# A change to a kernel

A Trainium2 kernel in Tile. Each change is traced through the code before it is run; then its result is given, and at the end why.

## The inputs

From the reference program:

~~~python
kernel_name = 'mk_adj_preln_d4_adj_512_9f3484'
~~~

The reference program's inputs, by name, type and shape:

~~~text
x: float32 [3327, 512]
adj: int32 [3327, 3327]
L0_gnn_W: float32 [8, 512, 64]
L0_gnn_a1: float32 [8, 64]
L0_gnn_a2: float32 [8, 64]
L1_gnn_W: float32 [512, 512]
L1_gnn_a_l: float32 [4, 128]
L1_gnn_a_r: float32 [4, 128]
L2_gnn_W: float32 [512, 512]
L2_gnn_a: float32 [1, 8, 128]
L3_gnn_W_self: float32 [512, 512]
L3_gnn_b_self: float32 [512]
L3_gnn_W_nb: float32 [512, 512]
L3_gnn_b_nb: float32 [512]
L3_gnn_W_comb: float32 [1024, 512]
L3_gnn_b_comb: float32 [512]
~~~

## The kernel

This version passes the check below. Parts that the changes do not touch are left out, as marked.

~~~python
from contextlib import ExitStack
import concourse.bass as bass
import concourse.tile as tile
from concourse import mybir
from concourse.masks import make_identity
from concourse._compat import with_exitstack
F32 = mybir.dt.float32
BF16 = mybir.dt.bfloat16
I32 = mybir.dt.int32
U32 = mybir.dt.uint32
FP8 = mybir.dt.float8e4
F32R = mybir.dt.float32r
AF = mybir.ActivationFunctionType
ALU = mybir.AluOpType
AX = mybir.AxisListType
PSUM = bass.MemoryType.PSUM
DRAM = bass.MemoryType.DRAM
P = 128
EPS = 1e-5
SLOPE = 0.2
S_MIN = 1e-35
BIG = 2.0 ** 30
S2_MAX = 30.0
S_CLIP = 40.0
GP_ON_DVE = [(5, 12, 19), tuple(range(18, 26)), (4, 9, 14, 19, 24)]
KIND = "bssvv"
@with_exitstack
def tile_gnn(ctx: ExitStack, tc: tile.TileContext, x, adj, W0, a01, W1, al, ar, W2, a2,
             Ws, bs, Wn, bn, Wc, bc, out):
    nc = tc.nc
    N, D = x.shape
    NT = (N + P - 1) // P
    KC = D // P
    main = ctx.enter_context(ExitStack())
    def pn(t):
        return min(P, N - t * P)
    PER = 4
    chunks = [(t, min(PER, NT - t)) for t in range(0, NT, PER)]
    where = {t0 + k: (c, k) for c, (t0, n) in enumerate(chunks) for k in range(n)}
    JG = [(0, 6), (6, 6), (12, 6), (18, 4), (22, 4)]
    JM = max(n for _, n in JG)
    jwhere = {j0 + i: (g, i) for g, (j0, n) in enumerate(JG) for i in range(n)}
    heads = [8, 4, 8]
    WMAX = PER * P
    const = main.enter_context(tc.tile_pool(name="const", bufs=1))
    dram = main.enter_context(tc.tile_pool(name="scratch", bufs=1, space=DRAM))
    ps = main.enter_context(tc.tile_pool(name="ps", bufs=2, space=PSUM))
    accs = main.enter_context(tc.tile_pool(name="accs", bufs=4, space=PSUM))
    ident = const.tile([P, P], F32, name="ident")
    make_identity(nc, ident)
    identb = const.tile([P, P], BF16, name="identb")
    nc.vector.tensor_copy(identb, ident)
    negI = const.tile([P, P], F32, name="negI")
    nc.vector.tensor_scalar(negI, ident, -1.0, None, op0=ALU.mult)
    ones_row = const.tile([16, P], F32, name="ones_row")
    nc.vector.memset(ones_row, 1.0)
    neghalf = const.tile([P, 1], F32, name="neghalf")
    nc.vector.memset(neghalf, -0.5)
    deg2 = const.tile([P, NT], F32, name="deg2")
    nc.vector.memset(deg2, 2.0)
    rdeg2 = const.tile([P, NT], F32, name="rdeg2")
    bias = const.tile([P, D], F32, name="bias")
    dg1 = const.tile([P, NT, P], FP8, name="dg1")
    flagf = const.tile([1, 1], F32, name="flagf")
    nc.vector.memset(flagf, 0.0)
    A_BUFS = [7, 6, 8]
    xs = [x] + [[dram.tile([n * P, D], F32, name=f"x{l}_{c}") for c, (_, n) in enumerate(chunks)]
                for l in range(1, 4)]
    maskd = [[dram.tile([P, nt, nj, P], FP8, name=f"mask_{c}_{g}") for g, (_, nj) in enumerate(JG)]
             for c, (_, nt) in enumerate(chunks)]
    s1d = [[dram.tile([H, nt, P], F32, name=f"s1_{l}_{c}") for c, (_, nt) in enumerate(chunks)]
           for l, H in enumerate(heads)]
    def dims(l):
        H = heads[l]
        DA = D // H + 1
        AO = -(-(3 * DA + 1) // 8) * 8 if l != 1 else 3 * DA + 1
        return H, DA, AO, 2 * AO
    abd = []
    for l in range(3):
        H, DA, AO, HW = dims(l)
        if l == 1:
            abd.append([dram.tile([H, 2, P, nj, AO], BF16, name=f"ab{l}_{g}") if KIND[g] == "b" else
                        dram.tile([H, 2, P, nj, 2 * DA], F32, name=f"ab{l}_{g}") for g, (_, nj) in enumerate(JG)])
        else:
            abd.append([dram.tile([H, P, nj, HW], BF16, name=f"ab{l}_{g}") for g, (_, nj) in enumerate(JG)])
    y1d = [dram.tile([n * P, D], F32, name=f"y1_{c}") for c, (_, n) in enumerate(chunks)]
    y2d = [dram.tile([P, nj, 2, D], F32, name=f"y2_{g}") for g, (_, nj) in enumerate(JG)]
    Xd = [dram.tile([D, D], F32, name=f"X{i}") for i in range(2)]
    def x_rows(l, t):
        if l == 0:
            return x[t * P:t * P + pn(t), :]
        c, k = where[t]
        return xs[l][c][k * P:k * P + pn(t), :]
    mk = main.enter_context(tc.tile_pool(name="mk", bufs=6))
    work = main.enter_context(ExitStack())
    pre = work.enter_context(tc.tile_pool(name="pre", bufs=2))
    def transposed(src, pool, name, bufs=2, behind=None):
        tp = ps.tile([P, KC, P], F32, name="tp", bufs=2)
        for k in range(KC):
            tr = nc.tensor.transpose(tp[:, k, :], src[:, k * P:(k + 1) * P], ident)
            if k == 0 and behind:
                after(tr, behind)
        dst = pool.tile([P, KC, P], F32, name=name, bufs=bufs)
        copied.append(nc.scalar.copy(dst, tp).ins.name)
        return dst
    def after(inst, name):
        tc.add_manual_dep(inst.ins, name, mybir.DependencyInfo(mybir.DependencyClass.NoSync,
                                                               mybir.DependencyReason.SCHED_ONLY))
    def move(eng, to, src, n):
        m = n - n % 16
        ld = eng.dma_start(to[:m], src[:m])
        return [ld] if m == n else [ld, eng.dma_start(to[m:n], src[m:n])]
# ... lines 113 to 117 left out
    WW = D // 2 + 8
    def load_comb(i):
        wc = pre.tile([P, KC, 2 * WW], F32, name="w")
        wc = wc[:, :, :D]
        ld = nc.sync.dma_start(wc, Wc[i * D:(i + 1) * D, :].rearrange("(c p) o -> p c o", p=P))
        after(ld, stored["gate"])
        return wc
    class Fusion:
        def __init__(self, i, wc):
            self.i, self.wc, self.w = i, wc, {}
            self.w_src, self.b_src = ((Ws, bs), (Wn, bn))[i]
        def load(self, k, behind):
            self.w[k] = pre.tile([P, D], F32, name="xt")
            after(nc.gpsimd.dma_start(self.w[k], self.w_src[k * P:(k + 1) * P, :]), behind)
        def block(self, k, behind):
            w = self.w.pop(k)
            wT = transposed(w, pre, "hT", 2, behind)
            pw = ps.tile([P, D], F32, name="mm")
            for m in range(KC):
                nc.tensor.matmul(pw, wT[:, m, :], self.wc[:, m, :], start=(m == 0), stop=(m == KC - 1))
            nc.scalar.copy(w, pw)
            nc.gpsimd.dma_start(Xd[self.i][k * P:(k + 1) * P, :], w)
        def load_biases(self):
            if self.i == 0:
                after(nc.gpsimd.dma_start(bias, bc.partition_broadcast(P)), stored["gate"])
            self.b = pre.tile([P, KC], F32, name="bv", bufs=1)
            with nc.allow_non_contiguous_dma(reason="512 values"):
                after(nc.gpsimd.dma_start(self.b, self.b_src.rearrange("(c p) -> p c", p=P)), stored["gate"])
        def biases(self, behind):
            pb = ps.tile([P, D], F32, name="mm")
            for m in range(KC):
                mm = nc.tensor.matmul(pb, self.b[:, m:m + 1].to_broadcast([P, P]), self.wc[:, m, :],
                                      start=(m == 0), stop=(m == KC - 1))
                if m == 0:
                    after(mm, behind)
            nc.vector.tensor_add(bias, bias, pb)
    def mask_steps(pool, t, g):
# ... lines 155 to 159 left out
        def load():
            at = q["at"] = pool.tile([P, JM * P], BF16, name="at", bufs=4)
            if n < P:
                nc.vector.memset(at, 0.0)
            elif w < nj * P:
                nc.vector.memset(at[:, w:nj * P], 0.0)
            ld = nc.gpsimd.dma_start(at[:n, :w], adj[t * P:t * P + n, j0 * P:j0 * P + w])
            after(ld, gone[-1] if gone else stored[NT - 1] if c else relus[-3])
        def turn():
            at = q["at"]
            if c == 0:
                tp = q["tp"] = ps.tile([P, 8, P], BF16, name="tp", bufs=2)
                for j in range(nj):
                    nc.tensor.transpose(tp[:, j, :], at[:, j * P:(j + 1) * P], identb)
                compare()
            else:
                tp = q["tp"] = mp.tile([P, JM, P], BF16, name="tr", bufs=5)
                tr = nc.sync.dma_start(tp[:, :nj], at[:, :nj * P], transpose=True)
                after(tr, gone[-1] if gone else stored[NT - 1])
        def compare():
            tp = q["tp"]
            st = masks0[g][:, k] if c == 0 else pool.tile([P, JM, P], FP8, name="st", bufs=4)[:, :nj]
# ... lines 182 to 184 left out
            if j0 <= t < j0 + nj:
                d = pool.tile([P, P], BF16, name="d", bufs=1)
# ... lines 187 to 193 left out
        def store():
            nc.sync.dma_start(maskd[c][g][:, k], q["st"])
            hooks.done += 1
        return (load, turn) if c == 0 else (load, lambda: None, turn, lambda: None, compare, store)
    def mask_view(c, g):
        nt, nj = chunks[c][1], JG[g][1]
        m = mk.tile([P, PER * JM * P], FP8, name="m")
        return m[:, :nt * nj * P].rearrange("p (k j i) -> p k j i", k=nt, j=nj)
# ... lines 202 to 215 left out
    def set_loops(loops, behind=None):
        for to, d in loops:
            cp = nc.gpsimd.tensor_copy(to, d)
            if behind:
                after(cp, behind)
    class Layer:
        pass
    DH = D // 8
    a_srcs = [a01, (al, ar), (a2[0, :, :DH], a2[0, :, DH:])]
    def open_layer(l):
        L = Layer()
        L.l = l
        L.to_store = []
        if l == 3:
            L.w = []
            for i in range(2):
                w = pre.tile([P, KC, 2 * WW], F32, name="w")[:, :, :D]
# ... lines 233 to 235 left out
        H = heads[l]
        DK = D // H
        H2 = H // 2
        w = pre.tile([P, KC, 2 * WW], F32, name="w")[:, :, :2 * (D // 2 + H)]
        L.w = w.rearrange("p c (f o) -> p c f o", f=2)
        av = []
        for i in range(2):
            av.append(pre.tile([P, 2, H2, DK], F32, name="h"))
# ... lines 244 to 247 left out
        for k in range(KC):
            for f in range(2):
# ... lines 250 to 253 left out
                else:
                    W = (W1, W2)[l - 1]
# ... lines 256 to 258 left out
        def fold(i, k):
            pr = pre.tile([P, 2, H2, DK], F32, name="e" if l or i else "AB", bufs=1)
            m = (nc.gpsimd if l == 0 and i else nc.vector).tensor_mul(
                pr, L.w[:, k, :, :D // 2].rearrange("p f (g o) -> p f g o", g=H2), av[i])
            if gone or i:
                after(m, gone[-1] if gone else relus[1])
            nc.vector.tensor_reduce(L.w[:, k, :, D // 2 + i * H2:D // 2 + (i + 1) * H2], pr, AX.X, ALU.add)
        hooks.small = [lambda i=i, k=k: fold(i, k) for k in range(KC) for i in range(2)]
        L.ks2 = pre.tile([P, NT, H], F32, name="ks2")
        L.ns2 = pre.tile([P, NT, H], F32, name="ns2")
        L.s12 = pre.tile([P, 2, NT, H], F32, name="s12", bufs=1)
        nc.vector.memset(L.s12, 0.0)
        return L
    def norm(xt, pool, behind=None):
        st = pre.tile([P, 6], F32, name="st", bufs=4)
        bn = nc.vector.bn_stats(st, xt)
        if behind:
            after(bn, behind)
        mv = pre.tile([P, 4], F32, name="mv", bufs=4)
        stats.append(nc.vector.bn_aggr(mv[:, 0:2], st).ins.name)
        nc.gpsimd.tensor_scalar(mv[:, 2:3], mv[:, 1:2], EPS, None, op0=ALU.add)
        nc.gpsimd.tensor_tensor(mv[:, 2:3], mv[:, 2:3], neghalf, ALU.pow)
        nc.gpsimd.tensor_scalar(mv[:, 3:4], mv[:, 0:1], mv[:, 2:3], -1.0, op0=ALU.mult, op1=ALU.mult)
        return mv
    def normed(xt, mv, pool, behind=None):
        h = pool.tile([P, D], F32, name="h", bufs=2)
        act = nc.scalar.activation(h, xt, AF.Relu, bias=mv[:, 3:4], scale=mv[:, 2:3])
        if behind:
            after(act, behind)
        relus.append(act.ins.name)
        return h
    def high(v):
        b = v.bitcast(BF16)
        names = "abcd"[:len(v.shape) - 1]
        return b.rearrange(f"p {' '.join(names[:-1])} ({names[-1]} two) -> p {' '.join(names)} two", two=2)[..., 1]
    def pieces(L, t, AB, pool, first, behind=None):
        l = L.l
        g, jj = jwhere[t]
        H, DA, AO, HW = dims(l)
        o, two = (t % 2, 2) if first else (0, 1)
        if o == 0:
            L.pt = pool.tile([P, H, 2, two, AO] if l == 1 else [P, H, two, HW], BF16, name="pt", bufs=3 if first else 2)
        pt = L.pt
        def dst(s, a):
            if l == 1:
                return pt[:, :, a, o, s * DA:(s + 1) * DA]
            return pt[:, :, o, a * AO + s * DA:a * AO + (s + 1) * DA]
        r = pool.tile([P, 2, H, DA], F32, name="r", bufs=2 if first else 1)
# ... lines 307 to 331 left out
    def products(L, pws, hT, o, e):
        for f, pw in enumerate(pws):
            for k in range(KC):
                mm = nc.tensor.matmul(pw[:, o:e], hT[:, k, :], L.w[:, k, f, o:e], start=(k == 0), stop=(k == KC - 1))
                if o and k == 0:
                    after(mm, L.mm)
                L.mm = mm.ins.name
    def projected(L, t, hT, first, pws=None):
        l, n = L.l, pn(t)
        H, DA, AO, HW = dims(l)
        H2 = H // 2
        full = D // 2 + H
        if pws:
            products(L, pws, hT, D // 2, full)
        else:
            pws = [(accs if first else ps).tile([P, full], F32, name="acc" if first else "mm") for f in range(2)]
            products(L, pws, hT, 0, D // 2 if first and t < 2 else full)
            if first and t < 2:
                return pws
        for f, pw in enumerate(pws):
            nc.vector.tensor_scalar(L.s12[:n, :, t, f * H2:(f + 1) * H2],
                                    pw[:n, D // 2:].rearrange("p (i h) -> p i h", i=2), -S_CLIP, S_CLIP,
                                    op0=ALU.max, op1=ALU.min)
        return pws
    def scaled(L, t, pws, pool, first, behind=None):
        H, DA, AO, HW = dims(L.l)
        DK, H2 = DA - 1, H // 2
        s2 = L.s12[:, 1, t, :]
        AB = pool.tile([P, 2, H, DA], F32, name="AB", bufs=2 if first else 1)
        ex = nc.scalar.activation(AB[:, 0, :, DK], s2, AF.Exp)
        if behind:
            after(ex, behind)
        ex = nc.scalar.activation(AB[:, 1, :, DK], s2, AF.Exp, scale=SLOPE)
        if behind:
            after(ex, behind)
        for f in range(2):
            hs = slice(f * H2, (f + 1) * H2)
            nc.vector.tensor_mul(AB[:, :, hs, :DK],
                                 pws[f][:, None, :D // 2].rearrange("p a (h d) -> p a h d", h=H2).to_broadcast([P, 2, H2, DK]),
                                 AB[:, :, hs, DK:DA].to_broadcast([P, 2, H2, DK]))
        return AB
    def parts(L, t, AB, pool, first, behind=None):
        l = L.l
        g, jj = jwhere[t]
        H, DA, AO, HW = dims(l)
        H2 = H // 2
        if l == 1 and KIND[g] != "b":
            for f in range(2):
                hs = slice(f * H2, (f + 1) * H2)
                pt = pool.tile([P, H2, 2, 2, DA], F32R, name="pt", bufs=2)
                v = pt.rearrange("p h a s d -> p s a h d")
                cp = nc.scalar.copy(v[:, 0], AB[:, :, hs])
                if behind:
                    after(cp, behind)
                nc.vector.tensor_sub(v[:, 1], AB[:, :, hs], v[:, 0].bitcast(F32))
                L.to_store.append((abd[l][g][hs, :, :, jj, :].rearrange("h a p w -> p h a w"),
                                   pt.rearrange("p h a s d -> p h a (s d)").bitcast(F32)))
        else:
            pieces(L, t, AB, pool, first, behind)
        if t == JG[g][0] + JG[g][1] - 1:
            js = slice(JG[g][0], t + 1)
            nc.vector.tensor_scalar(L.ks2[:, js], L.s12[:, 1, js, :], BIG, None, op0=ALU.mult)
            nc.vector.tensor_scalar(L.ns2[:, js], L.s12[:, 1, js, :], -1.0, None, op0=ALU.mult)
    def project_last(L, t, hT, i, behind=None):
        n = pn(t)
        c, kk = where[t]
        g, jj = jwhere[t]
        pw = ps.tile([P, D], F32, name="mm")
        for k in range(KC):
            mm = nc.tensor.matmul(pw, hT[:, k, :], L.w[i][:, k, :], start=(k == 0), stop=(k == KC - 1))
            if k == 0 and behind:
                after(mm, behind)
        L.mm = mm.ins.name
        if i == 0:
            def add():
                y = pre.tile([P, D], F32, name="AB", bufs=1)
                sm = nc.vector.tensor_add(y, pw, bias)
                if behind:
                    after(sm, stats[-chunks[-1][1]])
                move(nc.sync, y1d[c][kk * P:kk * P + n, :], y, n)
            if behind:
                return add
            add()
        else:
            pt = pre.tile([P, 2, D], F32R, name="pt")
            nc.scalar.copy(pt[:, 0], pw)
            nc.vector.tensor_sub(pt[:, 1], pw, pt[:, 0].bitcast(F32))
            nc.sync.dma_start(y2d[g][:, jj], pt.bitcast(F32))
    def send_s1(L, t, pool, first):
        c, k = where[t]
        t0, nt = chunks[c]
        if k + 1 < nt:
            return
        H = heads[L.l]
        tps = ps.tile([PER * H, P], F32, name="mm" if first else "tp", bufs=2)
        nc.tensor.transpose(tps[:nt * H], L.s12[:, 0, t0:t0 + nt, :].rearrange("p t h -> p (t h)"), ident)
        s1t = pool.tile([PER * 8, P], F32, name="s1t", bufs=2)
        nc.scalar.copy(s1t[:nt * H], tps[:nt * H])
        (nc.sync if first else nc.gpsimd).dma_start(s1d[L.l][c].rearrange("h t p -> t h p"), s1t[:nt * H])
    def node_stages(L, t, get_x, pool, first=False):
        q = {}
        late = L.l == 3 and t >= NT - 4
        def behind():
            return gone[-1] if gone else None
        def statistics():
            q["mv"] = norm(q["x"], pool, relus[-2] if first and t > 1 else behind())
        def relu():
            q["h"] = normed(q["x"], q["mv"], pool, copied[-1] if t == NT - 1 and not first else behind())
        def turn():
            b = L.mm if t == NT - 1 and not first else behind()
            q["hT"] = transposed(q["h"], mp, "A", A_BUFS[2], b) if late else transposed(q["h"], pool, "hT", 2, b)
        def own():
            if late:
                left.append(lambda: project_last(L, t, q["hT"], 0, gone[-1]))
            else:
                project_last(L, t, q["hT"], 0)
        def send():
            for to, pt in L.to_store:
                nc.sync.dma_start(to, pt)
            L.to_store = []
            send_s1(L, t, pool, first)
        if first:
            stages = [lambda: (q.update(x=get_x()), statistics(), relu(), get_x(7 if t else 2)), turn,
                      lambda: parts(L, t, scaled(L, t, projected(L, t, q["hT"], first, q.get("pws")), pool, first), pool,
                                    first), send]
            if t > 1:
                stages.insert(2, lambda: None)
            if t == 0:
                stages.insert(2, lambda: q.update(pws=projected(L, t, q["hT"], first)))
            elif t == 1:
                stages[1] = lambda: (turn(), q.update(pws=projected(L, t, q["hT"], first)))
            return stages
        stages = [lambda: q.update(x=get_x()), statistics, relu, turn]
        if L.l == 3:
            return stages + [lambda: project_last(L, t, q["hT"], 1), own]
        return stages + [lambda: q.update(pw=projected(L, t, q["hT"], first)),
                         lambda: q.update(AB=scaled(L, t, q["pw"], pool, first, behind())),
                         lambda: parts(L, t, q["AB"], pool, first, behind()), send]
    def close_terms(L):
        l = L.l
        H = heads[l]
        s2v = L.s12[:, 1].rearrange("p t h -> p h t")
        ex = pre.tile([P, 2 * H], F32, name="ex", bufs=1)
        nc.vector.tensor_reduce(ex[:, :H], s2v, AX.X, ALU.max)
        nc.vector.tensor_reduce(ex[:, H:], s2v, AX.X, ALU.min)
        nc.vector.tensor_scalar(ex[:, H:], ex[:, H:], -1.0, None, op0=ALU.mult)
        tp = ps.tile([2 * H, P], F32, name="tp", bufs=2)
        nc.tensor.transpose(tp, ex, ident)
        m = pre.tile([16, 1], F32, name="mx", bufs=1)
        nc.vector.tensor_reduce(m[:2 * H], tp, AX.X, ALU.max)
        dgm = pre.tile([16, 16], F32, name="dgm", bufs=1)
        nc.vector.tensor_scalar(dgm[:2 * H, :2 * H], ident[:2 * H, :2 * H], m[:2 * H], None, op0=ALU.mult)
        pM = ps.tile([P, 2 * H], F32, name="mm")
        nc.tensor.matmul(pM, ones_row[:2 * H, :], dgm[:2 * H, :2 * H], start=True, stop=True)
        M = pre.tile([P, 2 * H], F32, name="M", bufs=1)
        nc.vector.tensor_copy(M, pM)
        fl = pre.tile([1, 1], F32, name="fl", bufs=1)
        nc.vector.tensor_reduce(fl, M[0:1, :], AX.X, ALU.max)
        nc.vector.tensor_scalar(fl, fl, S2_MAX, None, op0=ALU.is_gt)
        nc.vector.tensor_max(flagf, flagf, fl)
        L.c = pre.tile([P, NT, 2, H], F32, name="cpm")
        Mb = M[:, None, :H].to_broadcast([P, NT, H])
        s1v = L.s12[:, 0]
        uv = pre.tile([P, D], F32, name="e", bufs=1)
        u, v = [uv[:, o:o + NT * H].rearrange("p (t h) -> p t h", h=H) for o in (0, D // 2)]
        nc.vector.tensor_scalar(u, Mb, SLOPE, None, op0=ALU.mult)
        nc.vector.tensor_scalar(v, s1v, 1.0 - SLOPE, None, op0=ALU.mult)
        nc.vector.tensor_sub(L.c[:, :, 0, :], v, u)
        nc.vector.scalar_tensor_tensor(L.c[:, :, 0, :], Mb, -1.0, L.c[:, :, 0, :], op0=ALU.mult, op1=ALU.min)
        nc.vector.tensor_add(v, v, Mb)
        nc.vector.tensor_max(v, v, u)
        nc.vector.tensor_scalar(L.c[:, :, 1, :], v, -1.0, None, op0=ALU.mult)
        nc.scalar.activation(L.c, L.c, AF.Exp)
    class Hooks:
        def __init__(self):
            self.masks, self.tiles, self.flying, self.small, self.done = [], [], [], [], 0
        def run(self, every, n, masks=1, steps=1):
            for st in list(self.flying):
                for _ in range(min(steps, len(st))):
                    st.pop(0)()
                if not st:
                    self.flying.remove(st)
            if self.small:
                self.small.pop(0)()
            if self.tiles and n % every == 0:
                st = self.tiles.pop(0)
                st.pop(0)()
                self.flying.append(st)
            for _ in range(masks):
                if self.masks:
                    self.masks.pop(0)()
        def drain(self):
            while self.tiles or self.flying:
                self.run(1, 0, 0)
    def real(a, g, ks, th):
        nj = JG[g][1]
        k0, k1 = ks[0], ks[-1] + 1
        t = mp.tile([P, 2, nj, P], F32R, name="ts" if KIND[g] == "s" else "tv", bufs=3 if KIND[g] == "s" else 2)
        (nc.scalar.copy if KIND[g] == "s" else nc.vector.tensor_copy)(t[:, :k1 - k0, :nj], th[a][g][:, k0:k1])
        return t
    ahead = {}
    early = {}
    def pieces_tile(L, pool, g):
        nj = JG[g][1]
        HW = dims(L.l)[3]
        if L.l == 0 and nj == 4 and gone:
            tl = mp.tile([P, nj * HW], BF16, name="abx", bufs=4)
        else:
            tl = pool.tile([P, JM * HW], BF16, name="ab", bufs=6 if L.l == 0 else 7)
        return tl[:, :nj * HW].rearrange("p (j w) -> p j w", j=nj)
    def matrices(L, nt, h, g, s1v, mask, pt, gt):
        l = L.l
        j0, nj = JG[g]
        gv, pv = [t[:, :nt * nj * P].rearrange("p (k j i) -> p k j i", k=nt, j=nj) for t in (gt, pt)]
        gu, pu = [t[:, :nt * nj * P].bitcast(U32) for t in (gt, pt)]
        mu = mask.rearrange("p k j i -> p (k j i)").bitcast(U32)
        def compare(jj):
            j = j0 + jj
            if j in GP_ON_DVE[l]:
                nc.vector.tensor_scalar(gv[:, :, jj, :], s1v, L.ns2[:, j, h:h + 1], 2.0,
                                        op0=ALU.is_gt, op1=ALU.mult, saturate=False)
            else:
                nc.scalar.activation(gv[:, :, jj, :], s1v, AF.Relu, bias=L.ks2[:, j, h:h + 1], scale=BIG,
                                     saturate=False)
        def split():
            nc.vector.tensor_tensor(pu, gu, mu, ALU.bitwise_and)
            if l != 1:
                nc.vector.tensor_tensor(gu, pu, mu, ALU.bitwise_xor)
        return pv, gv, (pu, mu), [lambda jj=jj: compare(jj) for jj in range(nj)] + [split]
    def score_rows(l, t0, nt, h):
        s1b = rp.tile([P, WMAX], F32, name="s1b", bufs=2)
        v = s1b[:, :nt * P].rearrange("p (k i) -> p k i", k=nt)
        nc.sync.dma_start(v, s1d[l][where[t0][0]][h].partition_broadcast(P))
        return v
    def attention(L, hooks, open_next, close):
        l = L.l
        H, DA, AO, HW = dims(l)
        DK = DA - 1
        masks = mask_tiles(0, l == 1) if l else masks0
        for c, (t0, nt) in enumerate(chunks):
            last = c + 1 == len(chunks)
            A = [mp.tile([P, D], F32, name="A", bufs=A_BUFS[l]) for _ in range(nt)]
            hook = 0
            for h in range(H):
                if last and h == H - 1:
                    for k in range(nt):
                        x_last[t0 + k] = load_x(l, t0 + k, mp, "A", A_BUFS[l], behind=gone[-1])
                    fusion = close()
                    if fusion:
                        fusion.load_biases()
# ... lines 582 to 585 left out
                for a in range(2 if l == 1 else 1):
                    row = []
                    for g, (_, nj) in enumerate(JG):
                        if l == 1:
                            tl = mp.tile([P, JM * 2 * DA], F32R, name="ab", bufs=7)
# ... lines 591 to 602 left out
                if c == 0 and h == (1 if l == 1 else 3):
                    stored["gate"] = ld.ins.name
                    N_ = open_next()
                th, flip = [[], []], []
                for g in range(len(JG)):
                    if g in early:
                        pv, gv = early.pop(g)
                    else:
                        pt = mp.tile([P, PER * JM * P], FP8, name="tht", bufs=10 if l == 1 else 7)
                        gt = pt if l == 1 else mp.tile([P, PER * JM * P], FP8, name="gt", bufs=7)
# ... lines 613 to 619 left out
                R = mp.tile([P, PER, 2, DA], F32, name="R", bufs=1)
                deg = l == 0 and h == 0
                for a in range(2 if l == 1 else 1):
# ... lines 623 to 627 left out
                    for ks, js in passes:
                        thr = {}
                        for j in js:
# ... lines 631 to 636 left out
                            for k in ks:
                                if j == 0:
                                    acc[k] = accs.tile([P, 512], F32, name="acc")
# ... lines 640 to 673 left out
                    if a == 0:
                        for pu, mu in flip:
                            nc.vector.tensor_tensor(pu, pu, mu, ALU.bitwise_xor)
                        if h == H - 1 and not last:
                            pending = loops
                if h == H - 1 and not last:
                    set_loops(pending, gone[-2])
                if c == 0 and h == 0:
                    close_terms(L)
                Rv = R[:, :nt]
                nc.vector.tensor_mul(Rv, Rv, L.c[:, t0:t0 + nt, :, h:h + 1].to_broadcast([P, nt, 2, DA]))
                num = R[:, :, 0, :]
                nc.vector.tensor_add(num[:, :nt], Rv[:, :, 0, :], Rv[:, :, 1, :])
                rc = mp.tile([P, PER, 1], F32, name="rc")
                nc.vector.tensor_scalar(rc[:, :nt], num[:, :nt, DK:DA], S_MIN, None, op0=ALU.max)
                nc.vector.reciprocal(rc[:, :nt], rc[:, :nt])
                for k in range(nt):
                    nc.vector.tensor_scalar(A[k][:, h * DK:(h + 1) * DK], num[:, k, :DK], rc[:, k], None, op0=ALU.mult)
                if deg:
                    dv = slice(t0, t0 + nt)
                    nc.vector.tensor_scalar(rdeg2[:, dv], deg2[:, dv], 2.0, None, op0=ALU.max)
                    nc.vector.reciprocal(rdeg2[:, dv], rdeg2[:, dv])
                if h == H - 2 and not last:
                    while l == 0 and hooks.done < (t0 + nt + chunks[c + 1][1]) * len(JG):
                        hooks.masks.pop(0)()
                    nmasks, loops = mask_tiles(c + 1, "later") if l == 1 else (mask_tiles(c + 1), [])
            masks = nmasks
            hooks.tiles += [node_stages(N_, t0 + k, lambda t=t0 + k, a=A[k]: finish(l, t, a), pre) for k in range(nt)]
        hooks.run(1, 0, 0)
        fusion = close()
        if fusion:
            for k in range(2):
                fusion.block(k, gone[-1])
            fusion.biases(gone[-1])
        adds = run_left()
        hooks.drain()
        for add in adds:
            add()
        if fusion:
            for k in range(2, KC):
                fusion.load(k, gone[-1])
                fusion.block(k, gone[-1])
        for add in run_left():
            add()
    y2 = []
    def load_y2(pool, g, name=None):
        tl = pool.tile([P, JG[g][1], 2, D], F32R, name=f"y2_{g}", bufs=1)
        ld = nc.gpsimd.dma_start(tl.bitcast(F32), y2d[g])
        if name:
            tc.add_manual_dep(ld.ins, name, mybir.DependencyInfo(mybir.DependencyClass.Sync,
                                                                 mybir.DependencyReason.DATA))
        y2.append(tl)
    x_last = {}
    def load_x(l, t, pool, *name, behind=None):
        n = pn(t)
        xt = pool.tile([P, D], F32, name=name[0], bufs=name[1])
        if n < P:
            st = (nc.gpsimd if behind else nc.vector).memset(xt, 0.0)
            if behind:
                after(st, behind)
        for ld in move(nc.gpsimd if behind else nc.sync, xt, x_rows(l, t), n):
            if behind or l == 0:
                after(ld, behind or gone[0])
        return xt
    def finish(l, t, a):
        n = pn(t)
        xt = x_last.pop(t) if t in x_last else load_x(l, t, pre, "xt", 2)
        e = pre.tile([P, D], F32, name="e", bufs=1)
        after(nc.scalar.activation(e, a, AF.Relu, scale=-1.0), gone[-1])
        nc.scalar.activation(e, e, AF.Exp, scale=-1.0)
        nc.vector.scalar_tensor_tensor(e, e, -1.0, a, op0=ALU.add, op1=ALU.max)
        nc.gpsimd.tensor_add(xt, xt, e)
        nc.gpsimd.dma_start(x_rows(l + 1, t), xt[:n])
        return xt
    hooks = Hooks()
    def lay_out(pool, *tags):
        for name, n, dt, bufs in tags:
            pool.tile([P, n], dt, name=name, bufs=bufs)
    left = []
    def run_left():
        adds = [project() for project in left]
        left.clear()
        return adds
    def in_steps(work):
        n = len(work[0])
        return [lambda ss=[work[i - s][s] for s in range(n)[::-1] if 0 <= i - s < len(work)]: [s() for s in ss]
                for i in range(len(work) + n - 1)]
    rp = work.enter_context(tc.tile_pool(name="rows", bufs=1))
    lay_out(rp, ("s1b", WMAX, F32, 2))
    masking = ExitStack()
    bp = masking.enter_context(tc.tile_pool(name="pieces", bufs=1))
    lay_out(bp, ("ab", JM * 400, BF16, 6))
    ip = masking.enter_context(tc.tile_pool(name="masks", bufs=1))
    with tc.tile_pool(name="first", bufs=1) as fp:
        lay_out(fp, ("pt", 16 * 400, BF16, 3), ("AB", 1040, F32, 2), ("r", 1040, F32, 2), ("hT", D, F32, 2))
        xa = []
        def first_x(t, lead=6):
            while len(xa) < min(NT, t + lead):
                u = len(xa)
                xt = fp.tile([P, D], F32, name="xt", bufs=7)
                if pn(u) < P:
                    nc.vector.memset(xt, 0.0)
                for ld in move(nc.scalar if u > 1 else nc.sync, xt, x_rows(0, u), pn(u)):
                    if relus:
                        after(ld, relus[-1])
                xa.append(xt)
            return xa[t]
        first_x(0, 2)
        L = open_layer(0)
        masks0 = [mask_view(0, g) for g in range(len(JG))]
        order = [(t, g) for g in range(len(JG)) for t in range(PER)]
        order += [(t, g) for t in range(PER, NT) for g in range(len(JG))]
        hooks.masks = in_steps([mask_steps(ip, t, g) for t, g in order[:20]])
        hooks.tiles = [node_stages(L, t, lambda lead=1, t=t: first_x(t, lead), fp, True) for t in range(NT)]
        folds, hooks.small = hooks.small, []
        for n in range(2):
            hooks.run(1, 0, 0)
        for f in folds:
            f()
        while hooks.tiles or hooks.flying:
            n += 1
            hooks.run(1, 0, 1 if n >= 4 else 0)
            if n == 7:
                early["s1"] = score_rows(0, 0, PER, 0)
            for g in range(3):
                if n == (8, 15, 21)[g]:
                    if g == 0:
                        b = pre.tile([P, KC, 2 * WW], F32, name="w").rearrange("p c o -> p (c o)")
                    else:
                        b = pre.tile([P, 8, 1, 400], BF16, name="pt", bufs=2).rearrange("p h o w -> p (h o w)")
                    b = b.bitcast(FP8)
                    s = PER * JM * P
                    pv, gv, _, steps = matrices(L, PER, 0, g, early["s1"], masks0[g], b[:, :s], b[:, s:2 * s])
                    hooks.small += steps
                    early[g] = pv, gv
        while hooks.small:
            hooks.small.pop(0)()
    A, R = [("A", D, F32, n) for n in A_BUFS], ("R", PER * 2 * 129, F32, 1)
    ab, gt, tht = ("ab", JM * 400, BF16, 7), ("gt", PER * JM * P, FP8, 7), ("tht", PER * JM * P, FP8, 7)
    tags = [[A[0], ("R", PER * 2 * 65, F32, 1), tht, ("tr", JM * P, BF16, 5), ("abx", 4 * 400, BF16, 4), gt],
            [A[1], ("ab", JM * 258, F32R, 7), R, ("ts", 2 * JM * P, F32R, 3), ("tv", 2 * 4 * P, F32R, 2), tht[:3] + (10,)],
            [A[2], ab, ("R", PER * 2 * 65, F32, 1), tht, gt]]
    hooks.masks = in_steps([mask_steps(ip, t, g) for t, g in order[20:]])
    for l in range(3):
        att = ExitStack()
        if l == 2:
            yp = main.enter_context(tc.tile_pool(name="early", bufs=1, side="right", reuse_waits="tile"))
        mp = att.enter_context(tc.tile_pool(name=f"att{l}", bufs=1, reuse_waits="tile"))
        lay_out(mp, *tags[l])
        nxt = []
        def open_next():
            nxt.extend([open_layer(l + 1), Fusion(l, load_comb(l)) if l < 2 else None])
            return nxt[0]
        def close():
            return nxt[1]
        attention(L, hooks, open_next, close)
        att.close()
        if l == 0:
            masking.close()
        L = nxt[0]
    dm = const.tile([P, 1], F32, name="dm")
    nc.vector.tensor_reduce(dm, deg2, AX.X, ALU.min)
    dt = ps.tile([1, P], F32, name="tp", bufs=2)
    nc.tensor.transpose(dt, dm, ident)
    dr = const.tile([1, 1], F32, name="dr")
    nc.vector.tensor_reduce(dr, dt, AX.X, ALU.min)
    nc.vector.tensor_scalar(dr, dr, 1.0, None, op0=ALU.is_lt)
    nc.vector.tensor_max(flagf, flagf, dr)
    work.close()
    with tc.tile_pool(name="agg", bufs=1, reuse_waits="tile") as op:
        y2n = [(f"y2_{g}", nj * 2 * D, F32R, 1) for g, (_, nj) in enumerate(JG)]
        lay_out(op, ("y1", D, F32, 3), ("xo", D, F32, 3), ("o", D, F32, 3), y2n[4], ("gap", 40 * 1024, FP8, 1),
                y2n[3], ("mf", JM * P, F32R, 6), y2n[1], y2n[2])
        rows = {}
        def own_rows(t):
            n = pn(t)
            c, k = where[t]
            y1 = op.tile([P, D], F32, name="y1", bufs=3)
            move(nc.sync, y1, y1d[c][k * P:k * P + n, :], n)
            xt = op.tile([P, D], F32, name="xo", bufs=3)
            move(nc.sync, xt, x_rows(3, t), n)
            rows[t] = y1, xt
        m0 = mask_tiles(0)
        for g in range(1, len(JG)):
            load_y2(op, g)
        for t in range(3):
            own_rows(t)
        for c, (t0, nt) in enumerate(chunks):
            masks = m0 if c == 0 else mask_tiles(c)
            kss = [range(nt)] if c == 0 else [[k] for k in range(nt)]
            for ks in kss:
                acc = {k: accs.tile([P, 512], F32, name="acc") for k in ks}
                for g, (j0, nj) in enumerate(JG):
                    for k in ks:
                        mf = op.tile([P, JM, P], F32R, name="mf", bufs=6)
                        if g % 2:
                            nc.vector.tensor_copy(mf[:, :nj], masks[g][:, k])
                        else:
                            nc.scalar.copy(mf[:, :nj], masks[g][:, k])
                        for jj in range(nj):
                            for s in range(2):
                                nc.tensor.matmul(acc[k], mf[:, jj, :], y2[g][:, jj, s, :],
                                                 start=(j0 + jj == 0 and s == 0), stop=(j0 + jj == NT - 1 and s == 1))
                for k in ks:
                    t = t0 + k
                    n = pn(t)
                    if t not in rows:
                        own_rows(t)
                    y1, xt = rows[t]
                    o = op.tile([P, D], F32, name="o", bufs=3)
                    nc.vector.scalar_tensor_tensor(o[:n], acc[k][:n], rdeg2[:n, t:t + 1], y1[:n], op0=ALU.mult, op1=ALU.add)
                    nc.vector.scalar_tensor_tensor(o[:n], o[:n], 0.0, xt[:n], op0=ALU.max, op1=ALU.add)
                    move(nc.sync, out[t * P:t * P + n, :], o, n)
    flag = const.tile([1, 1], I32, name="flag")
    nc.vector.tensor_copy(flag, flagf)
    wide = nc.values_load(flag, min_val=0, max_val=1, skip_runtime_bounds_check_because="a comparison gives 0 or 1")
    main.close()
    with tc.If(wide > 0):
        general_path(tc, x, adj, W0, a01, W1, al, ar, W2, a2, Ws, bs, Wn, bn, Wc, bc, out)
DOWN, UP = 2.0 ** -64, 2.0 ** 64
@with_exitstack
def general_path(ctx: ExitStack, tc: tile.TileContext, x, adj, W0, a01, W1, al, ar, W2, a2,
                 Ws, bs, Wn, bn, Wc, bc, out):
    nc = tc.nc
    N, D = x.shape
    NT = (N + P - 1) // P
    KC = D // P
    HD = 8
    DH = D // HD
    DA = DH + 1
    def pn(t):
        return min(P, N - t * P)
    per = 6
    chunks, t0 = [], 0
    n_ch = (NT + per - 1) // per
    for c in range(n_ch):
        n = (NT - t0 + (n_ch - c) - 1) // (n_ch - c)
        chunks.append((t0, n))
        t0 += n
    wid = [min(N, (t0 + n) * P) - t0 * P for t0, n in chunks]
    WMAX = max(n for _, n in chunks) * P
    where = {t0 + k: (c, k) for c, (t0, n) in enumerate(chunks) for k in range(n)}
    def splits(w):
        return [(s, min(512, w - s)) for s in range(0, w, 512)]
    const = ctx.enter_context(tc.tile_pool(name="gp_const", bufs=1))
    dram = ctx.enter_context(tc.tile_pool(name="gp_scratch", bufs=1, space=DRAM))
    ps = ctx.enter_context(tc.tile_pool(name="gp_ps", bufs=2, space=PSUM))
    accs = ctx.enter_context(tc.tile_pool(name="gp_accs", bufs=2, space=PSUM))
    maskT = [const.tile([P, NT, n * P], FP8, name=f"maskT{c}") for c, (_, n) in enumerate(chunks)]
    ident = const.tile([P, P], F32, name="ident")
    make_identity(nc, ident)
    identb = const.tile([P, P], BF16, name="identb")
    nc.vector.tensor_copy(identb, ident)
    ones_b = const.tile([P, 1], BF16, name="ones_b")
    nc.vector.memset(ones_b, 1.0)
    neghalf = const.tile([P, 1], F32, name="neghalf")
    nc.vector.memset(neghalf, -0.5)
    rdeg = const.tile([P, NT], F32, name="rdeg")
    iso = const.tile([P, NT], F32, name="iso")
    xs = [x] + [[dram.tile([n * P, D], F32, name=f"gx{l}_{c}") for c, (_, n) in enumerate(chunks)]
                for l in range(1, 4)]
    def x_rows(l, t):
        if l == 0:
            return x[t * P:t * P + pn(t), :]
        c, k = where[t]
        return xs[l][c][k * P:k * P + pn(t), :]
    def layernorm_relu(pool, l, t):
        n = pn(t)
        xt = pool.tile([P, D], F32, name="xt", bufs=3)
        nc.sync.dma_start(xt[:n], x_rows(l, t))
        st = pool.tile([P, 6], F32, name="st")
        nc.vector.bn_stats(st[:n], xt[:n])
        mv = pool.tile([P, 4], F32, name="mv")
# ... lines 947 to 951 left out
        h = pool.tile([P, D], F32, name="h")
        nc.scalar.activation(h[:n], xt[:n], AF.Relu, bias=mv[:n, 3:4], scale=mv[:n, 2:3])
        return h
    def transposed(pool, src, n, name):
        tp = ps.tile([P, KC, P], F32, name="tp")
        for k in range(KC):
            nc.tensor.transpose(tp[:, k, :n], src[:n, k * P:(k + 1) * P], ident[:n, :n])
        dst = pool.tile([P, KC, P], F32, name=name)
        nc.vector.tensor_copy(dst[:, :, :n], tp[:, :, :n])
        return dst
    att = ExitStack()
    ap_ = att.enter_context(tc.tile_pool(name="gp_att", bufs=1))
    wh = ap_.tile([P, NT, HD, DA], F32, name="wh")
    nc.gpsimd.memset(wh[:, :, :, DH:DA], 1.0)
    s2a = ap_.tile([P, NT, HD], F32, name="s2a")
    nc.vector.memset(s2a, 0.0)
    s2b = ap_.tile([P, NT, HD], F32, name="s2b")
    wmean = ap_.tile([P, D], F32, name="wmean")
    inv_n = ap_.tile([P, P], F32, name="inv_n")
    nc.vector.memset(inv_n, 1.0 / N)
    dg = [ap_.tile([P, NT, P], FP8, name=f"dg{i}") for i in range(2)]
    negI = ap_.tile([P, P], F32, name="negI")
    nc.vector.tensor_scalar(negI, ident, -1.0, None, op0=ALU.mult)
    QT = 7
    def load_mask(pool, t):
# ... lines 977 to 979 left out
        for j0 in range(0, NT, QT):
            nj = min(QT, NT - j0)
            w = min(nj * P, N - j0 * P)
            at = pool.tile([P, QT * P], BF16, name="at", bufs=3)
# ... lines 984 to 988 left out
            tp = ps.tile([P, 8, P], BF16, name="tp")
# ... lines 990 to 995 left out
    def degree(t):
        n = pn(t)
        c, k = where[t]
        dp = ps.tile([P, 1], F32, name="mm")
        for j in range(NT):
            m = pn(j)
            nc.tensor.matmul(dp[:n], maskT[c][:m, j, k * P:k * P + n], ones_b[:m],
                             start=(j == 0), stop=(j == NT - 1))
        nc.vector.tensor_scalar(iso[:n, t:t + 1], dp[:n], 0.5, None, op0=ALU.is_lt)
        nc.vector.tensor_scalar(rdeg[:n, t:t + 1], dp[:n], 1.0, None, op0=ALU.max)
        nc.vector.reciprocal(rdeg[:n, t:t + 1], rdeg[:n, t:t + 1])
    def set_diagonal(which):
        for t in range(NT):
            c, k = where[t]
            nc.gpsimd.tensor_copy(maskT[c][:, t, k * P:(k + 1) * P], dg[which][:, t, :])
    def exact_maximum(H, pool, u):
        for c, (t0, nt) in enumerate(chunks):
            w_ = wid[c]
            cm = pool.tile([P, per, HD], F32, name="cm")
            for h in range(H):
                run = pool.tile([P, WMAX], F32, name="run", bufs=1)
                nc.vector.memset(run, -0.5)
                for j in range(NT):
                    m = pn(j)
                    z = pool.tile([P, WMAX], F32, name="z", bufs=1)
# ... lines 1021 to 1023 left out
                for k in range(nt):
                    n = pn(t0 + k)
                    tp = ps.tile([P, P], F32, name="tp")
                    nc.tensor.transpose(tp[:n], run[:, k * P:k * P + n], ident)
                    nc.vector.tensor_reduce(cm[:n, k, h:h + 1], tp[:n], AX.X, ALU.max)
            for k in range(nt):
                n = pn(t0 + k)
                tp = ps.tile([HD, P], F32, name="tp")
# ... lines 1032 to 1034 left out
    def row_terms(l, H, pool, s1, rows):
        u = pool.tile([HD, N], F32, name="u", bufs=1)
        exact_maximum(H, pool, u)
        for s in range(0, N, 512):
# ... lines 1039 to 1041 left out
            cb = pool.tile([HD, 512], F32, name="cb")
            nc.vector.scalar_tensor_tensor(cb[:H, :n], uc, SLOPE, uc, op0=ALU.mult, op1=ALU.max)
            r = pool.tile([HD, 2, 512], F32, name="r")
# ... lines 1045 to 1048 left out
    def attention(l, H, w_src, a_src):
        DK = D // H
        sub = HD // H
        rows = dram.tile([H, 2, N], F32, name=f"growterms{l}")
        with tc.tile_pool(name=f"gp_pre{l}", bufs=2) as pre:
            w = pre.tile([P, KC, D], F32, name="w", bufs=1)
# ... lines 1055 to 1057 left out
            wa = pre.tile([P, 2, KC, HD], F32, name="wa", bufs=1)
            with tc.tile_pool(name=f"gp_score{l}", bufs=2) as sp:
                for i in range(2):
                    ab = sp.tile([P, H, DK], F32, name="ab")
                    nc.scalar.dma_start(ab, a_src[i].partition_broadcast(P))
                    for k in range(KC):
                        pr = sp.tile([P, H, DK], F32, name="pr")
                        nc.vector.tensor_mul(pr, w[:, k, :].rearrange("p (g o) -> p g o", g=H), ab)
                        nc.vector.tensor_reduce(wa[:, i, k, :H], pr, AX.X, ALU.add)
            s1 = pre.tile([HD, N], F32, name="s1", bufs=1)
            def project(lp, t, hT):
                n = pn(t)
                pw = ps.tile([P, D], F32, name="mm")
# ... lines 1071 to 1073 left out
                p2 = ps.tile([P, HD], F32, name="mm")
# ... lines 1075 to 1078 left out
                p1 = ps.tile([HD, P], F32, name="mm")
# ... lines 1080 to 1082 left out
            with tc.tile_pool(name=f"gp_ln{l}", bufs=2) as lp:
# ... lines 1084 to 1096 left out
            if l != 1:
                pm = ps.tile([P, D], F32, name="mm")
# ... lines 1099 to 1102 left out
            with tc.tile_pool(name=f"gp_rows{l}", bufs=2) as rp:
                row_terms(l, H, rp, s1, rows)
        with tc.tile_pool(name=f"gp_main{l}", bufs=2) as mp:
            def normalise(c, g, acc, A):
                _, nt = chunks[c]
                w_ = wid[c]
                ev = mp.tile([DA, WMAX], F32, name="ev")
                nc.scalar.copy(ev[:, :w_], acc[:DA, :w_])
                tp = ps.tile([P, nt, DA], F32, name="tp")
# ... lines 1112 to 1114 left out
                rc = mp.tile([P, per, 1], F32, name="rc")
# ... lines 1116 to 1120 left out
            def finish(c, A):
                t0, nt = chunks[c]
                for k in range(nt):
                    t = t0 + k
                    n = pn(t)
                    xt = mp.tile([P, D], F32, name="xt")
# ... lines 1127 to 1130 left out
                    e = mp.tile([P, D], F32, name="e")
# ... lines 1132 to 1136 left out
            def groups(c):
                nt = chunks[c][1]
                last = wid[c] - (nt - 1) * P
                return [(0, nt, P)] if last == P else [(0, nt - 1, P), (nt - 1, nt, last)]
            todo = []
            for c, (t0, nt) in enumerate(chunks):
                w_ = wid[c]
                A = mp.tile([P, per, D], F32, name="A", bufs=1)
                for h in range(H):
                    rb = mp.tile([P, 2, WMAX], F32, name="rb")
                    nc.sync.dma_start(rb[:, :, :w_], rows[h, :, t0 * P:t0 * P + w_].partition_broadcast(P))
                    acc = [accs.tile([P, WMAX], F32, name="acc") for _ in range(sub)]
                    for j in range(NT):
                        m = pn(j)
                        y = mp.tile([P, WMAX], F32, name="y", bufs=3)
# ... lines 1152 to 1155 left out
                        p = mp.tile([P, WMAX], F32, name="p", bufs=3)
# ... lines 1157 to 1169 left out
    def head_blocks(w):
        return lambda k: w[:, k * P:(k + 1) * P, :].rearrange("h p o -> p h o")
    def plain_blocks(w):
        return lambda k: w[k * P:(k + 1) * P, None, :]
    attention(0, 8, head_blocks(W0), a01)
    set_diagonal(1)
# ... lines 1176 to 1179 left out
    gp = ctx.enter_context(tc.tile_pool(name="gp_agg", bufs=1))
    wx = [gp.tile([P, KC, D], F32, name=f"wx{i}") for i in range(2)]
    bias = gp.tile([P, D], F32, name="bias")
    with tc.tile_pool(name="gp_fuse", bufs=1) as fp:
        wc = fp.tile([P, 2 * KC, D], F32, name="wc")
        nc.scalar.dma_start(wc, Wc.rearrange("(c p) o -> p c o", p=P))
        b = fp.tile([P, 2, KC], F32, name="b")
        nc.scalar.dma_start(bias, bc.partition_broadcast(P))
        for i, (w_src, b_src) in enumerate(((Ws, bs), (Wn, bn))):
            with nc.allow_non_contiguous_dma(reason="512 values"):
                nc.scalar.dma_start(b[:, i, :], b_src.rearrange("(c p) -> p c", p=P))
            w = fp.tile([P, KC, D], F32, name="w", bufs=2)
            nc.scalar.dma_start(w, w_src.rearrange("(c p) o -> p c o", p=P))
            for k in range(KC):
                wT = transposed(fp, w[:, k, :], P, "wT")
                pw = ps.tile([P, D], F32, name="mm")
# ... lines 1196 to 1198 left out
        pb = ps.tile([P, D], F32, name="mm")
# ... lines 1200 to 1203 left out
    hp = ctx.enter_context(tc.tile_pool(name="gp_hs", bufs=1))
    hs = hp.tile([P, NT, 3, D], BF16, name="hs")
    with tc.tile_pool(name="gp_ln3", bufs=2) as lp:
# ... lines 1207 to 1213 left out
    with tc.tile_pool(name="gp_out", bufs=2) as op:
        def aggregate(t):
            n = pn(t)
            c, k = where[t]
            pa = accs.tile([P, D], F32, name="acc")
            for j in range(NT):
                m = pn(j)
                for s in range(3):
                    nc.tensor.matmul(pa[:n], maskT[c][:m, j, k * P:k * P + n], hs[:m, j, s, :],
                                     start=(j == 0 and s == 0), stop=(j == NT - 1 and s == 2))
            ag = op.tile([P, D], F32, name="ag")
            nc.scalar.activation(ag[:n], pa[:n], AF.Copy, scale=rdeg[:n, t:t + 1])
            return t, ag
        def dense(t, ag):
            n = pn(t)
            tp = ps.tile([P, KC, P], F32, name="tp")
# ... lines 1230 to 1233 left out
            hT = op.tile([P, KC, P], F32, name="hT")
            nc.vector.tensor_copy(hT[:, :, :n], tp[:, :, :n])
            aT = transposed(op, ag, n, "aT")
            po = ps.tile([P, D], F32, name="mm")
# ... lines 1238 to 1241 left out
            xt = op.tile([P, D], F32, name="xt")
            nc.sync.dma_start(xt[:n], x_rows(3, t))
            o = op.tile([P, D], F32, name="o")
# ... lines 1245 to 1254 left out
_INS = ["x", "adj", "L0_gnn_W", "L0_gnn_a1", "L0_gnn_a2", "L1_gnn_W", "L1_gnn_a_l", "L1_gnn_a_r", "L2_gnn_W",
        "L2_gnn_a", "L3_gnn_W_self", "L3_gnn_b_self", "L3_gnn_W_nb", "L3_gnn_b_nb", "L3_gnn_W_comb", "L3_gnn_b_comb"]
_OUT = ((3327, 512), "float32")
def kernel(**inputs):
# ... lines 1259 to 1265 left out
    for name in _INS:
        a = _np.ascontiguousarray(inputs[name])
        arrays[f"in_{name}_dram"] = a
        args.append(nc.dram_tensor(f"in_{name}_dram", a.shape, _mybir.dt.from_np(a.dtype), kind="ExternalInput").ap())
    out = nc.dram_tensor("out_0_dram", _OUT[0], _mybir.dt.from_np(_np.dtype(_OUT[1])), kind="ExternalOutput").ap()
# ... lines 1271 to 1276 left out
~~~

## The check

Each version is built for the chip and then run in the instruction-level simulator with its race detector on. The run must end, and the outputs must be finite and agree with the reference within bounds. A version can fail by a data race, a semaphore race, a deadlock, NaN or inf, wrong values, a read of memory that it has not written, or a refusal by the build. The simulator fills memory that was never written with NaN and refuses most reads of bytes that still belong to an earlier tile. Tile gives a tile its slot at its first write; tiles of one tag take their slots in the order in which the code first writes them, while other ready work may be reordered; a deadlock over slots is found when the kernel is built. The race detector takes semaphore waits and drains, with what follows from them, as order. Queue order serves between TensorE's matmuls and transposes, except in the row-tile case below; on another engine it does not order a compute instruction's write after an earlier compute instruction's read, whatever the distance. It also counts as data races, when nothing orders them, two engines on one PSUM bank and 32-partition quadrant, reads included; two matmuls from different row tiles of one tiling mode into one bank and quadrant; and two Pool instructions in which different Q7 cores both read or both write the same 16 partitions, the cores being counted from each operand's start partition. A wait on an engine's compute instruction covers its earlier compute instructions. Most reads of SBUF or PSUM bytes last written under another tensor's name are refused, padding included.

## Change 1, to the kernel above

~~~diff
--- before.py
+++ after.py
@@ -456,6 +456,7 @@
                                     first), send]
             if t > 1:
                 stages.insert(2, lambda: None)
+                stages[0:1] = [lambda: (q.update(x=get_x()), statistics()), lambda: (relu(), get_x(7))]
             if t == 0:
                 stages.insert(2, lambda: q.update(pws=projected(L, t, q["hT"], first)))
             elif t == 1:
~~~

### Trace

1. The diff has one hunk, in `node_stages`, inside `if t > 1` of the `first` branch. After the empty stage goes in at index 2, `stages[0:1]` becomes two lambdas: `(q.update(x=get_x()), statistics())` and `(relu(), get_x(7))`. No shape, tag or bank is edited. What moves is the time of every later stage for t ≥ 2. It touches tags `xt` (7 slots), `st`/`mv` (4), `h` (2), `hT` (2), the list `relus`, and everything timed by the run counter `n`.

2. Stage lists. For t=0: start, turn, pws, parts, send. For t=1: start, turn+pws, parts, send. For t ≥ 2 the old list was start, turn, empty, parts, send (5). The new list is x+stats, relu, turn, empty, parts, send (6). `Hooks.run` advances each flying list by one stage in list order, then `small`, then starts one new tile. `for n in range(2)` makes runs 0 and 1, and the while loop begins with n=2, so tile t starts in run t.

3. Does the `xt` ring of 7 break? In run 3, B(2) runs relu(2), then `get_x(7)` extends `xa` to 9, and tile 8 takes the slot of tile 1, whose relu was in run 1. A middle trip: B(10) in run 11 brings tile 16 into the slot of tile 9, whose relu came in run 10. At t=25, `min(NT, ...)` loads nothing. A(t)'s `get_x()` finds its tile already in `xa`. This closes by `bufs=7` and the order relu, then load.

4. Does `relus[-2]` in `statistics` shift? At A(3) in run 3, B(2) has already run as a flying stage, so `relus` holds 0, 1, 2 and `relus[-2]` is relu(1), as before. At A(2) it is relu(0). The mask load uses `relus[-3]` from n=4, where `relus` now holds four entries, giving relu(1); the index exists.

5. Slots `mv`, `h`, `hT`. `mv` lives one run longer, and 4 slots cover it. h(t) is written in run t+1 and read by turn in run t+2, before B(t+1) in list order. hT(t) is written in run t+2 and read by parts in run t+4, where turn(t+2) comes later in the list. Two slots suffice. The t=0 and t=1 copies are last read in run 3, and turn(2) is in run 4.

6. Group terms `ks2`/`ns2`: do the early comparisons read them too soon? For g=0, `if n == (8, 15, 21)[g]` only appends closures after run 8. parts(5) was in run 8 and is now in run 9. In run 9 the flying stages precede `self.small.pop(0)()`, so the write of `L.ks2[:, js]` is traced before compare(0). For g=1, parts(11) is now in run 15 and for g=2 parts(17) is in run 21, both before the appended closures. These close.

7. `early["s1"] = score_rows(0, 0, PER, 0)` is different: it is called at once, after run n == 7. It issues `nc.sync.dma_start(v, s1d[l][where[t0][0]][h].partition_broadcast(P))`, reading `s1d[0][0]`. Who writes that? `send_s1` returns while `k + 1 < nt`. Chunk 0 has nt=4, so only t=3 writes it, in its last stage, `send`.

8. Timing of t=3. Before: start 3, turn 4, empty 5, parts 6, send 7, so the write was traced inside run 7, just ahead of `score_rows`. Now: x+stats 3, relu 4, turn 5, empty 6, parts 7, send 8. The `dma_start(s1d[L.l][c]...)` is traced in run 8, after the read. No other printed line writes `s1d[0][0]`, and t=0, 1, 2 return early.

9. Can dependency tracking repair it? Dependencies come from traced accesses. At the read there is no earlier writer of this DRAM tile, so no read-after-write wait exists; the later store can only be ordered after the read. The scratch tile has therefore not been written, on every schedule. `s1b` would then feed the three early `matrices` groups.

10. Remaining places. 21 mask steps (20 items, two stages) run from n=4 to 24, inside the loop, which now ends at run 30. The `pt` pairing keeps the parts order 2, 3, 4...; the body of `pieces` is partly left out and is not needed here.

11. Weighing: the rings and the early group terms hold. The certain fault is the read of `s1d[0][0]` one run before its only write, met in the first layer before any output. It should surface as a read of never-written memory; NaN further on would be only its consequence.

Verdict before the run: it reads memory that it has not written, or goes out of bounds (chance of passing: 3 in 100).

### Result

The version produced NaN or inf.

~~~text
NonfiniteError: s1_0_0_142 has 65536 nan elements, 100%
~~~

## Trying a fix

Steps 7 to 9 found this fault: `s1_0_0_142` is `s1d[0][0]`, and the 65536 NaN elements, 100%, are the 128 x 512 broadcast read of `score_rows`. The repair must trace that read after run 8's `send`, so only its trip number moves and the split stage stays.

~~~diff
--- before.py
+++ after.py
@@ -795,5 +795,5 @@
             n += 1
             hooks.run(1, 0, 1 if n >= 4 else 0)
-            if n == 7:
+            if n == 8:
                 early["s1"] = score_rows(0, 0, PER, 0)
             for g in range(3):
~~~

After run 8 the store of `s1d[0][0]` is already traced, so the broadcast load depends on it. The block still precedes the `for g` loop, whose g=0 branch needs `early["s1"]` at n == 8. Its comparisons start in run 9, after parts(5) writes `ks2` and `ns2`. No tile, slot or byte is added. What remains is a possible ordering fault elsewhere in the shifted schedule that the NaN hid; the traced rings make that unlikely. Chance of passing: 88 in 100.

The patched version passed the check.

The run confirms that with the read at `n == 8` the version with the six-stage lists is accepted in the simulator; the patched version was not run on a chip. The patch cures the fault, since the load now has a traced write to wait for. It keeps the stage split and gives up the one run that lay between the row load and the block that queues the g=0 comparisons. The printed lines show no other place to mend.

## Why change 1 failed

The rule comes from how Tile tracks accesses and from the stated check: a load waits for a store to the same tile only when that store is already traced, and never-written memory holds NaN. Before the change, tile 3 ran its start in run 3 and `send` in run 7, and `score_rows` was called just after that run returned. That order alone protected the read; nothing tied the literal 7 to the number of stages.

A chip would be harmed too: the load takes whatever the scratch holds, and the first head's early groups are computed from it.

The trace in hindsight. The outcome class was missed, though the cause was found: the check reported NaN, not a refused read. Steps 7 and 8 decided it, and both hold. Step 11 is false in "should surface as a read of never-written memory": the message is a NonfiniteError. The NaN is reported in the DRAM tile that the load reads. The run counts in steps 2 to 6 recount correctly. The failing run said nothing of the `ks2`/`ns2` timing; the patched version keeps the new stage split and passes, which agrees with steps 3 to 6. Step 10 left the body of `pieces` aside as not needed; the printed lines alone do not settle that part.

To carry over. When a stage is added to a software pipeline, recount the step at which each shifted stage writes and compare it with every read issued at a hard-coded step number, DRAM scratch included. A DRAM tile read before its first traced write can be reported as NaN in that tile.
